# A change to a kernel

A Trainium2 kernel in raw Bass. Each change is traced through the code before it is run; then its result is given, and at the end why.

## The inputs

From the reference program:

~~~python
kernel_name = 'mk_macaron_d2_jaxref_r4_281ae0'
~~~

The reference program's inputs, by name, type and shape:

~~~text
L0_attn_x: float32 [16, 512, 256]
L0_attn_Wqkv: float32 [3, 768, 256]
L0_attn_bqkv: float32 [3, 768]
L0_attn_Wout: float32 [3, 256, 256]
L0_attn_bout: float32 [3, 256]
L0_ffn_W_up: float32 [1024, 256]
L0_ffn_W_down: float32 [256, 1024]
L0_ffn_W_q: float32 [512, 256]
L0_ffn_keys: float32 [4, 64, 2, 64]
L0_ffn_down_embed: float32 [1024, 256]
L0_ffn_up_embed: float32 [1024, 256]
L1_attn_Wq: float32 [256, 256]
L1_attn_Wk: float32 [256, 256]
L1_attn_Wv: float32 [256, 256]
L1_ffn_W_r: float32 [256, 256]
L1_ffn_W_k: float32 [256, 256]
L1_ffn_W_v: float32 [256, 256]
L1_ffn_mu_r: float32 [256]
L1_ffn_mu_k: float32 [256]
~~~

## The kernel

This version passes the check below. Parts that the changes do not touch are left out, as marked.

~~~python
import itertools
from contextlib import ExitStack
import numpy as np
import concourse.bass as bass
from concourse import mybir
from concourse.alu_op_type import AluOpType as ALU
ACT = mybir.ActivationFunctionType
AX = mybir.AxisListType
F32 = mybir.dt.float32
F32R = mybir.dt.float32r
P = 128
B, S, D = 16, 512, 256
N = B * S
DC = D // P
# ... lines 15 to 17 left out
        self.group, self.step, self.unroll = group + step // unroll if step // unroll else group, step % unroll, unroll
# ... lines 19 to 22 left out
    def exists(self, first=0, last=None):
        if not isinstance(self.group, int):
            return True
        n = self.group * self.unroll + self.step
        return n >= first and (last is None or n < last)
# ... lines 28 to 33 left out
        self.sem, self.marks, self.inc = sem, marks, inc
    def mark(self, instruction, name=None):
        assert name is None or name in self.marks
        instruction.then_inc(self.sem, self.inc)
    def wait(self, engine, turn, name=None, alone=False):
        at = self.marks.index(name) + 1 if name else len(self.marks)
        n = len(self.marks) * self.inc
        engine.wait_ge(self.sem, turn.times(n, at * self.inc))
        if alone:
            engine.nop(nofuse=True)
# ... lines 44 to 57 left out
    def sbuf(self, name, *shape, dt=F32):
        return self.ctx.enter_context(self.nc.sbuf_tensor(f"{self.name}_{name}", [P, *shape], dt))
    def psum(self, name, *shape):
        return self.ctx.enter_context(self.nc.psum_tensor(f"{self.name}_{name}", [P, *shape], F32))
    def sem(self, name):
        return self.ctx.enter_context(self.nc.semaphore(f"{self.name}_{name}"))
    def track(self, name, *marks, inc=1):
        return Track(self.sem(name), *(marks or (name,)), inc=inc)
def matmul_split(pe, out, lhs, rhs, start, stop):
    (lh, ll), (rh, rl) = lhs, rhs
    pe.matmul(out, lh, rl, start=start, stop=False)
    pe.matmul(out, ll, rh, start=False, stop=False)
    return pe.matmul(out, lh, rh, start=False, stop=stop)
class Norm:
    def __init__(self, m, tiles, x_of, half):
        self.tiles, self.x_of, self.half = tiles, x_of, half
        self.bs, self.mv = m.sbuf("bs", 2, tiles, 6), m.sbuf("mv", 2, tiles, 2)
        self.ve, self.rstd = m.sbuf("ve", 2, tiles), m.sbuf("rstd", 2, tiles)
        self.d_ln = m.track("d_ln", "bn", "mv")
        self.g_ln = m.track("g_ln", "ve", "rstd")
        self.d_h = m.track("d_h")
    def statistics(self, dve, t):
        k, x = t.step % 2, self.x_of(t)
        for v in range(self.tiles):
            last = dve.bn_stats(self.bs[:, k, v, :], x[:, v, :])
        self.d_ln.mark(last, "bn")
        self.d_ln.wait(dve, t, "bn", alone=True)
        for v in range(self.tiles):
            last = dve.bn_aggr(self.mv[:, k, v, :], self.bs[:, k, v, :])
        self.d_ln.mark(last, "mv")
    def root(self, pool, t):
        k = t.step % 2
        self.d_ln.wait(pool, t, "mv", alone=True)
        self.g_ln.mark(pool.tensor_scalar(self.ve[:, k, :], self.mv[:, k, :, 1], EPS, None, ALU.add), "ve")
        self.g_ln.wait(pool, t, "ve")
        self.g_ln.mark(pool.tensor_tensor(self.rstd[:, k, :], self.ve[:, k, :],
                                          self.half[:, 0:1].to_broadcast([P, self.tiles]), ALU.pow), "rstd")
    def scale(self, dve, t, h):
        k, x = t.step % 2, self.x_of(t)
        self.g_ln.wait(dve, t, "rstd")
        for v in range(self.tiles):
            last = dve.tensor_scalar(h[:, v, :], x[:, v, :], self.mv[:, k, v, 0:1],
                                     self.rstd[:, k, v:v + 1], ALU.subtract, ALU.mult)
        self.d_h.mark(last)
def slot_wait(e, tracks, t):
    k = len(tracks)
    e.wait_ge(tracks[t.step % k].sem, t.group * (16 * (t.unroll // k)) + 16 * (t.step // k + 1))
def row_tiles(a, t):
    return a[t.rows(S), :].rearrange("(v p) d -> p v d", p=P)
HEADS, KEYS, TOP = 4, 64, 8
# ... lines 108 to 110 left out
V = 2
EC = EXPERTS // P
HALF = EC // 2
def expert_ffn(nc, name, src, dst, w):
    with ExitStack() as ctx:
        m = Memory(nc, ctx, name)
        ws = [m.sbuf(f"ws{k}", DC, 2 * HEADS * KEYS, dt=F32R) for k in "hl"]
# ... lines 118 to 121 left out
        ident, half = m.sbuf("ident", P), m.sbuf("half", 1)
        xt = [m.sbuf(f"xt{k}", V, D) for k in range(4)]
        yt = [m.sbuf(f"yt{k}", V, D) for k in range(2)]
        h = m.sbuf("h", V, D)
        hT = [[m.sbuf(f"hT{r}{k}", DC, V * P, dt=F32R) for k in "hl"] for r in range(4)]
# ... lines 127 to 139 left out
        raw = [q[0][:, n, :] for n in range(2 * DC)]
# ... lines 141 to 147 left out
        s_id, s_q, s_e, s_z, s_fold, s_ws, s_hi, s_lo = (
            m.sem(k) for k in ("s_id", "s_q", "s_e", "s_z", "s_fold", "s_ws", "s_hi", "s_lo"))
        s_ld = [m.track(f"s_ld{k}", inc=16) for k in range(4)]
        s_st = [m.track(f"s_st{k}", inc=16) for k in range(2)]
        norm = Norm(m, V, lambda t: xt[t.step % 4], half)
        shift, a_h = m.sbuf("shift", 2, 2, V), m.track("a_h")
        g_shift = m.track("g_shift", "product", "shift")
        t_hT, a_hT, d_hT = m.track("t_hT"), m.track("a_hT"), m.track("d_hT")
        t_sim = m.track("t_sim", "0", "1")
        a_sim = m.track("a_sim", "0", "1")
        parts = [f"{v}{hd}" for v in range(V) for hd in range(HEADS)]
# ... lines 159 to 174 left out
        d_out = m.track("d_out", "0", "1")
        count, unroll = N // (V * P), 16
        rows = lambda a, t: a[t.rows(V * P), :].rearrange("(v p) d -> p v d", p=P)
        first, end = Turn(0, 0, unroll), Turn(count // unroll - 1, unroll - 1, unroll)
        with nc.Block() as block:
            @block.sync
            def _(sp):
                def load(t):
                    k = t.step % 4
                    sp.dma_start(xt[k][:], rows(src, t)).then_inc(s_ld[k].sem, 16)
                def store(t):
                    k = t.step % 2
                    d_out.wait(sp, t, "1")
                    sp.dma_start(rows(dst, t), yt[k][:]).then_inc(s_st[k].sem, 16)
# ... lines 189 to 195 left out
                for n, (k, t, c) in enumerate(split):
                    sp.dma_start(raw[n], w[k][c * P:(c + 1) * P, :]).then_inc(s_raw[n], 16)
# ... lines 198 to 202 left out
                def step(t):
                    if (t - 1).exists():
                        store(t - 1)
                    if (t + 3).exists(last=count):
                        load(t + 3)
                turns(sp, count, unroll, step)
                store(end)
                for k in range(2):
                    sp.wait_ge(s_st[k].sem, 16 * (count // 2))
            @block.gpsimd
            def _(pool):
# ... lines 214 to 230 left out
                def summed(t, v, k):
                    a_silu.wait(pool, t, f"back{v}" if k else f"front{v}")
# ... lines 233 to 238 left out
                def clamps(t, v):
                    d_mask.wait(pool, t, f"{v}tail")
                    g_tail.wait(pool, t, f"scale{v}")
                    g_tail.mark(pool.tensor_tensor(u8[:, v], u8[:, v], tail[:, v], ALU.mult), f"use{v}")
                def root(t):
                    k = t.step % 2
                    norm.root(pool, t)
                    norm.g_ln.wait(pool, t, "rstd")
                    g_shift.mark(pool.tensor_tensor(shift[:, k, 0, :], norm.mv[:, k, :, 0], norm.rstd[:, k, :], ALU.mult), "product")
                    g_shift.wait(pool, t, "product", alone=True)
                    g_shift.mark(pool.tensor_scalar(shift[:, k, 1, :], shift[:, k, 0, :], -1.0, None, ALU.mult), "shift")
                pool.wait_ge(s_z, 2)
# ... lines 251 to 283 left out
            def _(pe):
                def turn_h(t):
                    a_h.wait(pe, t)
# ... lines 287 to 293 left out
                def similar(t, v):
                    if v == 0:
                        a_hT.wait(pe, t)
# ... lines 297 to 339 left out
                def dense(t, v):
                    if v:
                        d_out.wait(pe, t, "0")
                    else:
                        a_hid.wait(pe, t, "3")
                        if (t - 1).exists():
                            d_out.wait(pe, t - 1, "1")
# ... lines 347 to 360 left out
                pe.wait_ge(s_id, 16)
# ... lines 362 to 365 left out
                pe.wait_ge(s_lo, DC)
# ... lines 367 to 369 left out
                pe.wait_ge(s_lo, 2 * DC)
# ... lines 371 to 406 left out
            def _(act):
                def normed(t):
                    k = t.step % 2
                    g_shift.wait(act, t)
                    slot_wait(act, s_ld, t)
                    if (t - 1).exists():
                        t_hT.wait(act, t - 1)
                    for v in range(V):
                        last = act.activation(h[:, v, :], xt[t.step % 4][:, v, :], ACT.Identity,
                                              bias=shift[:, k, 1, v:v + 1], scale=norm.rstd[:, k, v:v + 1])
                    a_h.mark(last)
                def turn_h(t):
                    t_hT.wait(act, t)
                    a_hT.mark(act.copy(hT[t.step % 4][0][:].rearrange("p c n -> p (c n)"), p_sim[:]))
# ... lines 421 to 433 left out
                def exps(t, v, heads):
                    d_top.wait(act, t, f"negm{v}")
                    for hd in heads:
                        g_grid.wait(act, t, f"{v}{hd}")
                        a_exp.mark(act.activation(grid[v][:, hd, :], grid[v][:, hd, :], ACT.Exp,
                                                  bias=negm[:, v, hd:hd + 1]), f"{v}{hd}")
                def turned(t, v, k):
                    t_wT.wait(act, t, f"{v}{k}")
                    if (t - 1).exists():
                        t_out.wait(act, t - 1, str(v))
                    a_wT.mark(act.copy(wT[v][:, k * HALF:(k + 1) * HALF, :], p_wT[:]), f"{v}{k}")
# ... lines 445 to 471 left out
                def upper(n):
                    k, t, c = split[n]
                    act.wait_ge(s_raw[n], 16)
                    act.copy(t[0][:, c, :], raw[n]).then_inc(s_hi, 1)
# ... lines 476 to 478 left out
                act.copy(ws[0][:].rearrange("p c n -> p (c n)"), p_dot[:]).then_inc(s_ws, 1)
# ... lines 480 to 514 left out
            def _(dve):
                def front(t):
                    slot_wait(dve, s_ld, t)
                    norm.statistics(dve, t)
                def turned(t):
                    a_hT.wait(dve, t)
                    x = hT[t.step % 4]
                    d_hT.mark(dve.tensor_tensor(x[1][:].rearrange("p c n -> p (c n)"), p_sim[:],
                                                x[0][:].rearrange("p c n -> p (c n)").bitcast(F32),
                                                ALU.subtract))
                def maxes(t, v, picks):
                    if picks[0] == 0:
                        a_sim.wait(dve, t, str(v), alone=True)
# ... lines 528 to 537 left out
                def best(t, v):
                    g_cand.wait(dve, t, str(v), alone=True)
                    if (t - 1).exists():
                        a_te.wait(dve, t - 1, str(v), alone=True)
# ... lines 542 to 549 left out
                def inverse(t, v):
                    a_te.wait(dve, t, str(v))
                    d_rz.mark(dve.tensor_reduce(z[:, v, :], te[:, v, :, 0:TOP], AX.X, ALU.add), f"z{v}")
                    d_rz.wait(dve, t, f"z{v}")
                    d_rz.mark(dve.reciprocal(rz[:, v, :], z[:, v, :]), f"rz{v}")
                def mask(t, v, hd):
# ... lines 556 to 564 left out
                    d_mask.mark(dve.scalar_tensor_tensor(out=p_u[:], in0=grid[v][:, hd, :],
                                                         scalar=te[:, v, hd, TOP - 1:TOP], in1=p_dot[:],
                                                         op0=ALU.is_ge, op1=ALU.mult), f"{v}{hd}")
                def weigh(t, v, hd):
# ... lines 569 to 571 left out
                    d_mul.mark(dve.scalar_tensor_tensor(out=q[v][:, hd, :], in0=p_u[:],
                                                        scalar=rz[:, v, hd:hd + 1], in1=grid[v][:, hd, :],
                                                        op0=ALU.mult, op1=ALU.mult), f"{v}{hd}")
                def tail_dots(t, v):
                    for hd in range(HEADS):
                        last = dve.scalar_tensor_tensor(
                            out=u8[:, v, hd, :], in0=te[:, v, hd, TOP:], scalar=te[:, v, hd, TOP - 1:TOP],
                            in1=p_dot[:, EXPERTS - 1:EXPERTS].to_broadcast([P, TOP]), op0=ALU.is_ge, op1=ALU.mult)
                    d_mask.mark(last, f"{v}tail")
                def output(t, v):
                    t_out.wait(dve, t, str(v))
                    if v == 0 and (t - 2).exists():
                        slot_wait(dve, s_st, t - 2)
                    d_out.mark(dve.scalar_tensor_tensor(
                        out=yt[t.step % 2][:, v, :], in0=p_y[:, v, :], scalar=0.5,
                        in1=xt[t.step % 4][:, v, :], op0=ALU.mult, op1=ALU.add), str(v))
                def lower(n):
                    k, t, c = split[n]
                    dve.wait_ge(s_hi, n + 1)
                    dve.tensor_tensor(t[1][:, c, :], raw[n], t[0][:, c, :].bitcast(F32), ALU.subtract).then_inc(s_lo, 1)
                dve.memset(kt, 0.0).then_inc(s_z, 1)
                dve.memset(half[:], -0.5).then_inc(s_z, 1)
                front(first)
                turned(first)
                dve.wait_ge(s_ws, 1)
                dve.tensor_tensor(ws[1][:].rearrange("p c n -> p (c n)"), p_dot[:],
                                  ws[0][:].rearrange("p c n -> p (c n)").bitcast(F32), ALU.subtract).then_inc(s_ws, 1)
                lower(0)
                lower(1)
                front(first + 1)
                maxes(first, 0, range(3 * HEADS))
                best(first, 0)
                lower(2)
                lower(3)
                maxes(first, 1, range(3 * HEADS))
                best(first, 1)
                front(first + 2)
                turned(first + 1)
                inverse(first, 0)
                def step(t):
                    before, after, later = (t - 1).exists(), (t + 1).exists(last=count), (t + 2).exists(last=count)
                    for v in range(V):
                        mask(t, v, 0)
                        if before:
                            output(t - 1, v)
                        weigh(t, v, 0)
                        if after:
                            maxes(t + 1, v, range(0, 3))
                        mask(t, v, 1)
                        if after:
                            maxes(t + 1, v, range(3, 5))
                        weigh(t, v, 1)
                        if after:
                            maxes(t + 1, v, range(5, 8))
                        mask(t, v, 2)
                        if after:
                            maxes(t + 1, v, range(8, 10))
                        weigh(t, v, 2)
                        if after:
                            maxes(t + 1, v, range(10, 12))
                        mask(t, v, 3)
                        tail_dots(t, v)
                        weigh(t, v, 3)
                        if after:
                            best(t + 1, v)
                        if v == 0:
                            inverse(t, 1)
                    if later:
                        turned(t + 2)
                    if (t + 3).exists(last=count):
                        front(t + 3)
                    if after:
                        inverse(t + 1, 0)
                turns(dve, count, unroll, step)
                output(end, 0)
                output(end, 1)
def channel_mix(nc, name, src, dst, w):
# ... lines 649 to 826 stand in the diff
SEGS = S // P
BRANCH_WEIGHT = float(np.float32(1) / np.float32(3))
def dilated_attention(nc, name, src, dst, w):
    with ExitStack() as ctx:
        m = Memory(nc, ctx, name)
        UR = BR * SEGS
        QUAD = 4
        ROWS = 8
        AHEAD = SEGS + 1
        EARLY = SEGS - 1
        wq, wk, wv = ([[m.sbuf(f"w{n}{br}{k}", DC, D, dt=F32R) for k in "hl"] for br in range(BR)] for n in "qkv")
        wo = m.sbuf("wo", BR, DC, D)
        bq, bk, bv = (m.sbuf(k, BR, DC) for k in ("bq", "bk", "bv"))
        par, qs = m.sbuf("par", 2), m.sbuf("qs", 2)
        bqs = m.sbuf("bqs", 2, BR, DC)
        spread = m.sbuf("spread", DC, P)
        bvr = m.sbuf("bvr", BR, DC, P)
        bo, bos = m.sbuf("bo", BR, D), m.sbuf("bos", 3, D)
        ident, half = m.sbuf("ident", P), m.sbuf("half", 1)
        xt = [m.sbuf(f"xt{k}", SEGS, D) for k in range(2)]
        xb = [m.sbuf(f"xb{k}", SEGS, D) for k in range(2)]
        yt = [m.sbuf(f"yt{k}", SEGS, D) for k in range(2)]
        h = m.sbuf("h", SEGS, D)
        hT = [[m.sbuf(f"hT{r}{k}", DC, S, dt=F32R) for k in "hl"] for r in range(2)]
        qz = [m.sbuf(f"qz{br}", DC, 2, S) for br in range(BR)]
        kT = [m.sbuf(f"kT{br}", DC, S) for br in range(BR)]
        va = [m.sbuf(f"va{br}", SEGS, MH // 2, 4, HD) for br in range(BR)]
        mneg = m.sbuf("mneg", QUAD, QUAD)
        z = [m.sbuf(f"z{k}", QUAD, QUAD) for k in range(2)]
        rz = m.sbuf("rz", SLOT)
        rzT = m.sbuf("rzT", P)
        ex = [m.sbuf(f"ex{k}", QUAD, QUAD, P) for k in range(2)]
        exT = [m.sbuf(f"exT{k}", QUAD, QUAD, P) for k in range(2)]
        rep = m.sbuf("rep", DC, P)
        raw = [ex[n // 2][:].rearrange("p i n q -> p (i n q)")[:, n % 2 * BR * DC * D:(n % 2 + 1) * BR * DC * D]
               .rearrange("p (r c d) -> p r c d", r=BR, c=DC) for n in range(3)]
        split = (("aq", wq), ("ak", wk), ("av", wv))
        oT = [[m.sbuf(f"oT{r}{br}", DC, S) for br in range(BR)] for r in range(2)]
# ... lines 865 to 868 left out
        p_v, p_rep = p_vr[:, 0, :], p_vr[:, 1, :].rearrange("p (c n) -> p c n", c=DC)
        p_o = p_ox[:, 0, :].rearrange("p (c n) -> p c n", c=DC)
        p_y, p_h = p_ox[:, 1, 0:P], p_ox[:, 1, P:2 * P]
        s_w, s_id, s_c, s_b = m.sem("s_w"), m.sem("s_id"), m.sem("s_c"), m.sem("s_b")
        rows, units = B, B * UR
        s_raw = [m.sem(f"s_raw{n}") for n in range(3)]
        s_hi, s_lo, s_p = m.sem("s_hi"), m.sem("s_lo"), m.sem("s_p")
        SETUP = 4
        quads = [str(b) for b in range(QUAD)]
        s_ld = [m.track(f"s_ld{k}", inc=16) for k in range(2)]
        s_st = [m.track(f"s_st{k}", inc=16) for k in range(2)]
        norm = Norm(m, SEGS, lambda r: xt[r.step % 2], half)
        g_xb = m.track("g_xb")
        parts = [str(b) for b in range(UR)]
        t_hT, d_hi, d_hT = (m.track(k, *parts) for k in ("t_hT", "d_hi", "d_hT"))
        t_qk, a_qk, t_v, a_v = (m.track(k) for k in ("t_qk", "a_qk", "t_v", "a_v"))
# ... lines 885 to 887 left out
        t_y, d_y = m.track("t_y", *parts), m.track("d_y", *parts)
        row_of = lambda t: Turn(t.group, t.step // UR, ROWS)
        ur_of = lambda t: t.step % UR
        first_unit, first_row = Turn(0, 0, ROWS * UR), Turn(0, 0, ROWS)
        last_unit = Turn(units // (ROWS * UR) - 1, ROWS * UR - 1, ROWS * UR)
        last_row = Turn(rows // ROWS - 1, ROWS - 1, ROWS)
# ... lines 894 to 911 left out
        with nc.Block() as block:
            @block.sync
            def _(sp):
                def load(r):
                    sp.dma_start(xt[r.step % 2][:], row_tiles(src, r)).then_inc(s_ld[r.step % 2].sem, 16)
                load(first_row)
                sp.dma_start(ident[:], w["ident"]).then_inc(s_id, 16)
                for n, (k, t) in enumerate(split):
                    sp.dma_start(raw[n], w[k].rearrange("r (c p) d -> p r c d", p=P)).then_inc(s_raw[n], 16)
                for t, k in ((bq, "abq"), (bk, "abk"), (bv, "abv"), (par, "parity")):
                    sp.dma_start(t[:], w[k]).then_inc(s_p, 16)
                load(first_row + 1)
                sp.dma_start(spread[0:SLOT], w["spread"]).then_inc(s_w, 16)
                sp.dma_start(bo[:].rearrange("p r d -> p (r d)"),
                             w["abo"].rearrange("(o r) d -> o (r d)", o=1).to_broadcast([P, BR * D])).then_inc(s_w, 16)
                sp.dma_start(wo[:], w["ao"].rearrange("r (c p) d -> p r c d", p=P)).then_inc(s_w, 16)
                def store(r):
                    d_y.wait(sp, r)
                    sp.dma_start(row_tiles(dst, r), yt[r.step % 2][:]).then_inc(s_st[r.step % 2].sem, 16)
                def step(r):
                    if (r + 2).exists(last=rows):
                        norm.d_h.wait(sp, r)
                        g_xb.wait(sp, r)
                        load(r + 2)
                    if (r - 1).exists():
                        store(r - 1)
                turns(sp, rows, ROWS, step)
                store(last_row)
                for k in range(2):
                    sp.wait_ge(s_st[k].sem, 16 * (rows // 2))
            @block.gpsimd
            def _(pool):
                pool.wait_ge(s_c, 1)
                def biased(r):
                    slot_wait(pool, s_ld, r)
                    if (r - 2).exists():
                        d_y.wait(pool, r - 2)
                    for v in range(SEGS):
                        last = pool.tensor_tensor(xb[r.step % 2][:, v, :], xt[r.step % 2][:, v, :], bos[:, 2, :], ALU.add)
                    g_xb.mark(last)
                def scale(r):
                    k = r.step % 2
                    norm.g_ln.wait(pool, r, "rstd", alone=True)
                    if (r - 1).exists():
                        t_hT.wait(pool, r - 1, "7", alone=True)
# ... lines 957 to 965 left out
                def step(t):
                    u, r = ur_of(t), row_of(t)
                    if u == 2 and (r + 2).exists(last=rows):
                        norm.root(pool, r + 2)
                        scale(r + 2)
                    if u == 7 and (r + 1).exists(last=rows):
                        biased(r + 1)
                turns(pool, units, ROWS * UR, step)
            @block.tensor
            def _(pe):
                pe.wait_ge(s_id, 16)
                def turn_h(r, b):
                    norm.d_h.wait(pe, r)
                    v, c = b // DC, b % DC
                    t_hT.mark(pe.transpose(p_h, h[:, v, c * P:(c + 1) * P], ident[:]), str(b))
# ... lines 981 to 1057 left out
                norm.d_h.wait(pe, first_row)
# ... lines 1059 to 1061 left out
                pe.wait_ge(s_lo, 3 * BR)
                for j in range(SEGS):
# ... lines 1064 to 1066 left out
                    if j == 1:
                        norm.d_h.wait(pe, first_row + 1)
# ... lines 1069 to 1073 left out
                pe.wait_ge(s_w, 16 * 3)
# ... lines 1075 to 1121 left out
            def _(act):
                def project(t):
# ... lines 1124 to 1126 left out
                    if j < DC:
                        for e in range(2):
                            last = act.activation(placed(qz[br][:, c, e, :], br), natural(p_pr[:], br), ACT.Identity,
                                                  bias=bqs[:, e, br, c:c + 1], scale=qs[:, e:e + 1])
                    else:
                        last = act.activation(placed(kT[br][:, c, :], br), natural(p_pr[:], br), ACT.Identity,
                                              bias=bk[:, br, c:c + 1])
                    a_qk.mark(last)
                def value(t):
                    br, j = ur_of(t) // SEGS, t.step % SEGS
                    t_v.wait(act, t)
                    a_v.mark(act.copy(va[br][:, j, :, 0:4:3, :], p_v.rearrange("p (h two d) -> p h two d", two=2, d=HD)))
                def exps(t, quads):
                    if quads[0] == 0 and (t - 2).exists():
                        t_ex.wait(act, t - 2, "3")
                    for i in quads:
                        d_max.wait(act, t, str(i))
                        for n in range(QUAD):
                            last = act.activation(ex[t.step % 2][:, i, n, :], p_s[i][:, n, :], ACT.Exp,
                                                  bias=mneg[:, i, n:n + 1], accum_out=z[t.step % 2][:, i, n:n + 1])
# ... lines 1147 to 1152 left out
                for n, (k, t) in enumerate(split):
                    act.wait_ge(s_raw[n], 16)
                    for br in range(BR):
                        act.copy(t[br][0][:], raw[n][:, br]).then_inc(s_hi, 1)
                for c in range(DC):
                    t_hT.wait(act, first_row, str((c + 1) * SEGS - 1))
                    act.copy(hT[0][0][:, c, :].rearrange("p (v n) -> p v n", n=P), p_s[c][:]).then_inc(d_hi.sem, SEGS)
# ... lines 1160 to 1177 left out
            def _(dve):
                dve.memset(half[:], -0.5).then_inc(s_c, 1)
# ... lines 1180 to 1183 left out
                def turn_h(r, b):
                    v, c = b // DC, b % DC
                    t_hT.wait(dve, r, str(b))
                    hi, lo = (x[:, c, v * P:(v + 1) * P] for x in hT[r.step % 2])
                    d_hi.mark(dve.tensor_copy(hi, p_h), str(b))
                    d_hi.wait(dve, r, str(b))
                    d_hT.mark(dve.tensor_tensor(lo, p_h, hi.bitcast(F32), ALU.subtract), str(b))
# ... lines 1191 to 1193 left out
                def turned(t, i):
                    t_ex.wait(dve, t, str(i))
                    if i == 0 and (t - 2).exists():
                        t_av.wait(dve, t - 2)
                    d_ex.mark(dve.tensor_copy(exT[t.step % 2][:, i, :, :], p_e[i][:]), str(i))
# ... lines 1199 to 1218 left out
                def put_out(r, b):
                    v, cols = b // 2, slice(b % 2 * P, (b % 2 + 1) * P)
                    t_y.wait(dve, r, str(b))
                    if b == 0:
                        g_xb.wait(dve, r)
                        if (r - 2).exists():
                            slot_wait(dve, s_st, r - 2)
                    d_y.mark(dve.scalar_tensor_tensor(out=yt[r.step % 2][:, v, cols], in0=p_y, scalar=BRANCH_WEIGHT,
                                                      in1=xb[r.step % 2][:, v, cols], op0=ALU.mult, op1=ALU.add), str(b))
                def evict(t):
                    u, r = ur_of(t), row_of(t)
                    next_row, part = part_of(t)
                    if next_row.exists(last=rows):
                        t_hT.wait(dve, next_row, str(part))
# ... lines 1233 to 1240 left out
                def statistics(r):
                    slot_wait(dve, s_ld, r)
                    norm.statistics(dve, r)
                def half_statistics(r, k):
                    slot_wait(dve, s_ld, r)
# ... lines 1246 to 1249 left out
                def means(r):
                    norm.d_ln.wait(dve, r, "bn", alone=True)
# ... lines 1252 to 1254 left out
                def lower(n):
                    dve.wait_ge(s_raw[n], 16)
                    for br in range(BR):
                        dve.wait_ge(s_hi, BR * n + br + 1)
                        dve.tensor_tensor(split[n][1][br][1][:], raw[n][:, br], split[n][1][br][0][:].bitcast(F32),
                                          ALU.subtract).then_inc(s_lo, 1)
# ... lines 1261 to 1264 left out
                dve.tensor_scalar(qs[:], par[:], HD ** -0.5, None, ALU.mult).then_inc(s_c, 1)
# ... lines 1266 to 1272 left out
                for c in range(DC):
                    d_hi.wait(dve, first_row, str((c + 1) * SEGS - 1))
                    hi, lo = (x[:, c, :].rearrange("p (v n) -> p v n", n=P) for x in hT[0])
                    dve.tensor_tensor(lo, p_s[c][:], hi.bitcast(F32), ALU.subtract).then_inc(d_hT.sem, SEGS)
                statistics(first_row + 1)
                t_hT.wait(dve, first_row + 1, str(SEGS - 1))
                hi, lo = (x[:, :, 0:2 * P].rearrange("p c (v n) -> p v c n", n=P) for x in hT[1])
# ... lines 1280 to 1283 left out
                for b in range(SEGS, UR - EARLY):
                    v, c = b // DC, b % DC
                    t_hT.wait(dve, first_row + 1, str(b))
                    hi, lo = (x[:, c, v * P:(v + 1) * P] for x in hT[1])
# ... lines 1288 to 1328 left out
NB = S // P
MASK = 2.0 ** 100
def batch_attention(nc, name, src, dst, w):
    with ExitStack() as ctx:
        m = Memory(nc, ctx, name)
        G, GB = 8, 2
        RING = 4
        AT = 6
        LATE = 4
# ... lines 1338 to 1342 left out
        ident, half = m.sbuf("ident", P), m.sbuf("half", 1)
# ... lines 1344 to 1346 left out
        xt = []
        norm = Norm(m, NB, lambda t: xt[t.step % 3], half)
        with ExitStack() as early:
# ... lines 1350 to 1354 left out
            wq, wk = ([e.sbuf(f"w{n}{k}", DC, D, dt=F32R) for k in "hl"] for n in "qk")
            e.sbuf("gap", DC, D)
            hT_lo = [e.sbuf(f"hT{k}l", DC, S, dt=F32R) for k in range(LATE)]
            wv = [e.sbuf(f"wv{k}", DC, D, dt=F32R) for k in "hl"]
        v_all = m.sbuf("v_all", B, NB, D)
        at = [m.sbuf(f"at{j}", B, P) for j in range(AT)]
        yt = [m.sbuf(f"yt{k}", GB, D) for k in range(2)]
        p_s = m.psum("p_s", B, P)
        p_o = m.psum("p_o", RING, GB, D)
        raw = [k_all[:, B - 1 - n, :, 0:D] for n in range(3)]
        hT = [(hT_hi[b], hT_lo[b % LATE]) for b in range(B)]
        p_tr, p_q = (p_s[:, 8 * k:8 * k + 8].rearrange("p (c x) s -> p c (x s)", c=DC) for k in range(2))
        p_k = p_o[:, 0:2].rearrange("p r g d -> p r (g d)")
        p_vs = [p_o[:, 2 * k:2 * k + 2].rearrange("p r g d -> p (r g) d") for k in (1, 0)]
        s_c, s_id, s_z = m.sem("s_c"), m.sem("s_id"), m.sem("s_z")
        s_w, s_hi, s_lo = m.sem("s_w"), m.sem("s_hi"), m.sem("s_lo")
        s_ld = [m.track(f"s_ld{k}", inc=16) for k in range(3)]
# ... lines 1372 to 1374 left out
        t_hT, a_hT, d_hT = m.track("t_hT"), m.track("a_hT"), m.track("d_hT")
        t_q, t_k, t_v = m.track("t_q"), m.track("t_k"), m.track("t_v")
        a_q, a_k = m.track("a_q", "row", "block"), m.track("a_k")
# ... lines 1378 to 1386 left out
        at_ = lambda n: Turn(0, n, 64)
# ... lines 1388 to 1399 left out
                def load(n):
                    sp.dma_start(xt[n % 3][:], row_tiles(src, Turn(0, n, 64))).then_inc(s_ld[n % 3].sem, 16)
# ... lines 1402 to 1448 left out
                def turn_h(n):
                    norm.d_h.wait(pe, at_(n))
                    if n:
                        d_hT.wait(pe, at_(n - 1))
                    for v in range(NB):
                        for c in range(DC):
                            last = pe.transpose(p_tr[:, c, v * P:(v + 1) * P], h[:, v, c * P:(c + 1) * P], ident[:])
                    t_hT.mark(last)
# ... lines 1457 to 1566 left out
                def turned(n):
                    t_hT.wait(act, at_(n))
                    a_hT.mark(act.copy(hT[n][0][:], p_tr))
                def weight(n, hi):
                    act.wait_ge(s_w, 16 * 3)
                    act.copy(hi[:], raw[n]).then_inc(s_hi, 1)
# ... lines 1573 to 1630 left out
                def front(n):
                    t = at_(n)
                    slot_wait(dve, s_ld, t)
                    norm.statistics(dve, t)
                    if n:
                        t_hT.wait(dve, at_(n - 1))
                    norm.scale(dve, t, h)
                def weight(n, ws):
                    dve.wait_ge(s_hi, n + 1)
                    dve.tensor_tensor(ws[1][:], raw[n], ws[0][:].bitcast(F32), ALU.subtract).then_inc(s_lo, 1)
                def turned(n):
                    a_hT.wait(dve, at_(n))
                    d_hT.mark(dve.tensor_tensor(hT[n][1][:], p_tr, hT[n][0][:].bitcast(F32), ALU.subtract))
# ... lines 1644 to 1697 left out
                def output(qb, some):
                    for g in some:
                        n = group_of[qb, g]
                        t_o.wait(dve, at_(n))
                        dve.wait_ge(s_x[n % 2], 16 * (n // 2 + 1))
                        if n >= 2:
                            dve.wait_ge(s_y[n % 2], 16 * (n // 2))
                        d_y.mark(dve.tensor_tensor(yt[n % 2][:], p_o[:, n % RING], xo[n % 2][:], ALU.add))
# ... lines 1706 to 1728 left out
    src = x
    for n, (stage, name) in enumerate(stages):
        dst = out if n == len(stages) - 1 else nc.dram_tensor(f"x_{name}", (N, D), F32, kind="Internal").ap()
        stage(nc, name, src, dst, w)
        src = dst
# ... lines 1734 to 1738 left out
    qkv, bias = i["L0_attn_Wqkv"][:BR], i["L0_attn_bqkv"][:BR]
# ... lines 1740 to 1771 left out
~~~

## The check

Each version is built for the chip and then run in the instruction-level simulator with its race detector on. The run must end, and the outputs must be finite and agree with the reference within bounds. A version can fail by a data race, a semaphore race, a deadlock, NaN or inf, wrong values, a read of memory that it has not written, or a refusal by the build. The simulator fills memory that was never written with NaN and refuses most reads of bytes that still belong to an earlier tile.

## Change 1, to the kernel above

~~~diff
--- before.py
+++ after.py
@@ -649,178 +649,251 @@
     with ExitStack() as ctx:
         m = Memory(nc, ctx, name)
         T = S // P
-        wr, wk, wv = (m.sbuf(k, DC, D) for k in ("wr", "wk", "wv"))
-        mu = m.sbuf("mu", 2, DC)
+        wr, wk = ([m.sbuf(f"w{n}{k}", DC, D, dt=F32R) for k in "hl"] for n in "rk")
+        raw = [m.sbuf(f"raw{n}", DC, D) for n in range(2)]
+        wv = m.sbuf("wv", DC, D)
+        mu, rest = m.sbuf("mu", 2, DC), m.sbuf("rest", 2, DC)
         ident, half = m.sbuf("ident", P), m.sbuf("half", 1)
-        xt = [m.sbuf(f"xt{k}", T, D) for k in range(4)]
+        xt = [m.sbuf(f"xt{k}", T, D) for k in range(5)]
         yt = [m.sbuf(f"yt{k}", T, D) for k in range(2)]
         h = m.sbuf("h", T, D)
-        hT = m.sbuf("hT", DC, 1 + S)
-        diff = m.sbuf("diff", DC, S)
-        xr, xk = ([m.sbuf(f"{n}{k}", DC, S) for k in range(2)] for n in ("xr", "xk"))
-        rs, ks, rk = m.sbuf("rs", T, D), m.sbuf("ks", DC, S), m.sbuf("rk", T, D)
+        shift = m.sbuf("shift", 2, 2, T)
+        old = [m.sbuf(f"old{n}", DC, S) for n in "kr"]
+        mix = [[m.sbuf(f"x{n}{k}", DC, S) for k in range(2)] for n in "kr"]
+        parts = [[[m.sbuf(f"x{n}{k}{p}", DC, S, dt=F32R) for p in "hl"] for k in range(2)] for n in "kr"]
+        relu = m.sbuf("relu", DC, S)
+        ks = [m.sbuf(f"ks{k}", DC, S) for k in range(2)]
+        rs = [m.sbuf(f"rs{k}", T, D) for k in range(2)]
+        rk = m.sbuf("rk", T, D)
         p_tr, p_k = m.psum("p_tr", DC, S), m.psum("p_k", DC, S)
         p_r, p_v = m.psum("p_r", T, D), m.psum("p_v", T, D)
-        s_w, s_id, s_z = m.sem("s_w"), m.sem("s_id"), m.sem("s_z")
-        s_ld = [m.track(f"s_ld{k}", inc=16) for k in range(4)]
+        s_w, s_mu, s_id, s_z = m.sem("s_w"), m.sem("s_mu"), m.sem("s_id"), m.sem("s_z")
+        s_hi, s_lo = m.sem("s_hi"), m.sem("s_lo")
+        s_ld = [m.track(f"s_ld{k}", inc=16) for k in range(5)]
         s_st = [m.track(f"s_st{k}", inc=16) for k in range(2)]
-        norm = Norm(m, T, lambda t: xt[t.step % 4], half)
-        t_hT, a_hT = m.track("t_hT"), m.track("a_hT")
-        d_mix = m.track("d_mix", "diff", "xk", "xr")
+        norm = Norm(m, T, lambda t: xt[t.step % 5], half)
+        g_shift = m.track("g_shift", "product", "shift")
+        a_h, t_hT = m.track("a_h"), m.track("t_hT")
+        a_old, d_mix = m.track("a_old", "k", "r"), m.track("d_mix", "k", "r")
+        a_mix, g_mix = m.track("a_mix", "k", "r"), m.track("g_mix", "k", "r")
         t_k, t_r, t_v = m.track("t_k"), m.track("t_r"), m.track("t_v")
-        a_k = m.track("a_k", "relu", "square")
+        a_relu, d_ks = m.track("a_relu"), m.track("d_ks")
         a_r = m.track("a_r")
         d_out = m.track("d_out", "rk", "y")
-        count, unroll = B, 8
+        at_ = lambda n: Turn(0, n, 64)
         with nc.Block() as block:
             @block.sync
             def _(sp):
-                def load(t):
-                    sp.dma_start(xt[t.step % 4][:], row_tiles(src, t)).then_inc(s_ld[t.step % 4].sem, 16)
-                load(Turn(0, 0, unroll))
+                def load(n):
+                    sp.dma_start(xt[n % 5][:], row_tiles(src, at_(n))).then_inc(s_ld[n % 5].sem, 16)
+                def store(n):
+                    d_out.wait(sp, at_(n), "y")
+                    sp.dma_start(row_tiles(dst, at_(n)), yt[n % 2][:]).then_inc(s_st[n % 2].sem, 16)
+                load(0)
                 sp.dma_start(ident[:], w["ident"]).then_inc(s_id, 16)
-                for t, k in ((wr, "wr"), (wk, "wk"), (wv, "wv")):
-                    sp.dma_start(t[:], w[k].rearrange("(c p) d -> p c d", p=P)).then_inc(s_w, 16)
                 with nc.allow_non_contiguous_dma(reason="256 words, once"):
-                    for n, k in enumerate(("mu_r", "mu_k")):
-                        sp.dma_start(mu[:, n, :], w[k].rearrange("(c p) -> p c", p=P)).then_inc(s_w, 16)
-                def store(t):
-                    d_out.wait(sp, t, "y")
-                    sp.dma_start(row_tiles(dst, t), yt[t.step % 2][:]).then_inc(s_st[t.step % 2].sem, 16)
-                for n in range(1, 3):
-                    load(Turn(0, n, unroll))
-                def step(t):
-                    if (t - 1).exists():
-                        store(t - 1)
-                    if (t + 3).exists(last=count):
-                        load(t + 3)
-                turns(sp, count, unroll, step)
-                store(Turn(0, count - 1, unroll))
+                    for n, k in enumerate(("mu_k", "mu_r")):
+                        sp.dma_start(mu[:, n, :], w[k].rearrange("(c p) -> p c", p=P)).then_inc(s_mu, 16)
+                for n, k in enumerate(("wk", "wr", "wv")):
+                    sp.dma_start((raw + [wv])[n][:], w[k].rearrange("(c p) d -> p c d", p=P)).then_inc(s_w, 16)
+                for n in range(1, 5):
+                    load(n)
+                for n in range(B):
+                    store(n)
+                    if n + 5 < B:
+                        load(n + 5)
                 for k in range(2):
-                    sp.wait_ge(s_st[k].sem, 16 * (count // 2))
+                    sp.wait_ge(s_st[k].sem, 16 * (B // 2))
             @block.gpsimd
             def _(pool):
-                pool.wait_ge(s_z, 2)
-                norm.root(pool, Turn(0, 0, unroll))
-                norm.root(pool, Turn(0, 1, unroll))
-                def step(t):
-                    if (t + 2).exists(last=count):
-                        norm.root(pool, t + 2)
-                turns(pool, count, unroll, step)
+                def root(n):
+                    t, k = at_(n), n % 2
+                    norm.root(pool, t)
+                    norm.g_ln.wait(pool, t, "rstd")
+                    g_shift.mark(pool.tensor_tensor(shift[:, k, 0, :], norm.mv[:, k, :, 0], norm.rstd[:, k, :], ALU.mult), "product")
+                    g_shift.wait(pool, t, "product", alone=True)
+                    g_shift.mark(pool.tensor_scalar(shift[:, k, 1, :], shift[:, k, 0, :], -1.0, None, ALU.mult), "shift")
+                def lower(n, x, mark):
+                    a_mix.wait(pool, at_(n), mark)
+                    if n >= 2:
+                        (t_k if x == 0 else t_r).wait(pool, at_(n - 2))
+                    hi, lo = parts[x][n % 2]
+                    g_mix.mark(pool.tensor_tensor(lo[:], mix[x][n % 2][:], hi[:].bitcast(F32), ALU.subtract), mark)
+                pool.wait_ge(s_z, 1)
+                root(0)
+                root(1)
+                lower(0, 0, "k")
+                lower(0, 1, "r")
+                root(2)
+                for n in range(B):
+                    if n + 1 < B:
+                        lower(n + 1, 0, "k")
+                        lower(n + 1, 1, "r")
+                    if n + 3 < B:
+                        root(n + 3)
             @block.tensor
             def _(pe):
-                pe.wait_ge(s_id, 16)
-                def turn_h(t):
-                    norm.d_h.wait(pe, t)
-                    if (t - 1).exists():
-                        a_hT.wait(pe, t - 1)
+                def turn_h(n):
+                    a_h.wait(pe, at_(n))
+                    if n:
+                        d_mix.wait(pe, at_(n - 1))
                     for v in range(T):
                         for c in range(DC):
                             last = pe.transpose(p_tr[:, c, v * P:(v + 1) * P], h[:, v, c * P:(c + 1) * P], ident[:])
                     t_hT.mark(last)
-                def keys(t):
-                    d_mix.wait(pe, t, "xk")
-                    if (t - 1).exists():
-                        a_k.wait(pe, t - 1, "relu")
+                def keys(n):
+                    if n == 0:
+                        pe.wait_ge(s_lo, 1)
+                    g_mix.wait(pe, at_(n), "k")
+                    if n:
+                        d_ks.wait(pe, at_(n - 1))
                     for i in range(DC):
                         for c in range(DC):
-                            last = pe.matmul(p_k[:, i, :], wk[:, c, i * P:(i + 1) * P], xk[t.step % 2][:, c, :],
-                                             start=c == 0, stop=c == DC - 1)
+                            last = matmul_split(pe, p_k[:, i, :], [a[:, c, i * P:(i + 1) * P] for a in wk],
+                                                [a[:, c, :] for a in parts[0][n % 2]], c == 0, c == DC - 1)
                     t_k.mark(last)
-                def receptance(t):
-                    d_mix.wait(pe, t, "xr")
-                    if (t - 1).exists():
-                        a_r.wait(pe, t - 1)
+                def receptance(n):
+                    if n == 0:
+                        pe.wait_ge(s_lo, 2)
+                    g_mix.wait(pe, at_(n), "r")
+                    if n:
+                        a_r.wait(pe, at_(n - 1))
                     for v in range(T):
                         for c in range(DC):
-                            last = pe.matmul(p_r[:, v, :], xr[t.step % 2][:, c, v * P:(v + 1) * P], wr[:, c, :],
-                                             start=c == 0, stop=c == DC - 1)
+                            last = matmul_split(pe, p_r[:, v, :], [a[:, c, v * P:(v + 1) * P] for a in parts[1][n % 2]],
+                                                [a[:, c, :] for a in wr], c == 0, c == DC - 1)
                     t_r.mark(last)
-                def values(t):
-                    a_k.wait(pe, t, "square")
-                    if (t - 1).exists():
-                        d_out.wait(pe, t - 1, "rk")
+                def values(n):
+                    d_ks.wait(pe, at_(n))
+                    if n:
+                        d_out.wait(pe, at_(n - 1), "rk")
                     for v in range(T):
                         for c in range(DC):
-                            last = pe.matmul(p_v[:, v, :], ks[:, c, v * P:(v + 1) * P], wv[:, c, :],
+                            last = pe.matmul(p_v[:, v, :], ks[n % 2][:, c, v * P:(v + 1) * P], wv[:, c, :],
                                              start=c == 0, stop=c == DC - 1)
                     t_v.mark(last)
-                turn_h(Turn(0, 0, unroll))
-                pe.wait_ge(s_w, 16 * 5)
-                def step(t):
-                    if (t + 1).exists(last=count):
-                        turn_h(t + 1)
-                    keys(t)
-                    receptance(t)
-                    values(t)
-                turns(pe, count, unroll, step)
+                pe.wait_ge(s_id, 16)
+                turn_h(0)
+                turn_h(1)
+                for n in range(B):
+                    keys(n)
+                    if n:
+                        values(n - 1)
+                    receptance(n)
+                    if n + 2 < B:
+                        turn_h(n + 2)
+                values(B - 1)
             @block.scalar
             def _(act):
-                act.wait_ge(s_z, 1)
-                def turned(t):
-                    t_hT.wait(act, t)
-                    if (t - 1).exists():
-                        d_mix.wait(act, t - 1, "xr")
-                    a_hT.mark(act.copy(hT[:, :, 1:], p_tr[:]))
-                turned(Turn(0, 0, unroll))
-                def step(t):
-                    if (t + 1).exists(last=count):
-                        turned(t + 1)
-                    t_k.wait(act, t)
-                    if (t - 1).exists():
-                        t_v.wait(act, t - 1)
-                    a_k.mark(act.activation(ks[:], p_k[:], ACT.Relu), "relu")
-                    a_k.wait(act, t, "relu")
-                    a_k.mark(act.activation(ks[:], ks[:], ACT.Square), "square")
-                    t_r.wait(act, t)
-                    if (t - 1).exists():
-                        d_out.wait(act, t - 1, "rk")
-                    a_r.mark(act.activation(rs[:], p_r[:], ACT.Sigmoid))
-                turns(act, count, unroll, step)
+                def scale(n):
+                    g_shift.wait(act, at_(n))
+                    if n:
+                        t_hT.wait(act, at_(n - 1))
+                    for v in range(T):
+                        last = act.activation(h[:, v, :], xt[n % 5][:, v, :], ACT.Identity,
+                                              bias=shift[:, n % 2, 1, v:v + 1], scale=norm.rstd[:, n % 2, v:v + 1])
+                    a_h.mark(last)
+                def former(n):
+                    t_hT.wait(act, at_(n))
+                    for x, mark in enumerate("kr"):
+                        if n:
+                            d_mix.wait(act, at_(n - 1), mark)
+                        for c in range(DC):
+                            last = act.activation(old[x][:, c, 1:], p_tr[:, c, 0:S - 1], ACT.Copy, scale=rest[:, x, c:c + 1])
+                        a_old.mark(last, mark)
+                def upper(n, x, mark):
+                    d_mix.wait(act, at_(n), mark)
+                    if n >= 2:
+                        (t_k if x == 0 else t_r).wait(act, at_(n - 2))
+                    a_mix.mark(act.copy(parts[x][n % 2][0][:], mix[x][n % 2][:]), mark)
+                def rectify(n):
+                    t_k.wait(act, at_(n))
+                    if n:
+                        d_ks.wait(act, at_(n - 1))
+                    a_relu.mark(act.activation(relu[:], p_k[:], ACT.Relu))
+                def sigmoid(n):
+                    t_r.wait(act, at_(n))
+                    if n >= 2:
+                        d_out.wait(act, at_(n - 2), "rk")
+                    a_r.mark(act.activation(rs[n % 2][:], p_r[:], ACT.Sigmoid))
+                def weight(n, ws):
+                    act.wait_ge(s_w, 16 * 3)
+                    act.copy(ws[0][:], raw[n][:]).then_inc(s_hi, 1)
+                scale(0)
+                weight(0, wk)
+                act.wait_ge(s_z, 5)
+                former(0)
+                scale(1)
+                upper(0, 0, "k")
+                weight(1, wr)
+                upper(0, 1, "r")
+                for n in range(B):
+                    if n + 1 < B:
+                        former(n + 1)
+                    if n:
+                        sigmoid(n - 1)
+                    rectify(n)
+                    if n + 1 < B:
+                        upper(n + 1, 0, "k")
+                        upper(n + 1, 1, "r")
+                    if n + 2 < B:
+                        scale(n + 2)
+                sigmoid(B - 1)
             @block.vector
             def _(dve):
-                dve.memset(hT[:, :, 0:1], 0.0).then_inc(s_z, 1)
                 dve.memset(half[:], -0.5).then_inc(s_z, 1)
-                def mix(t):
-                    a_hT.wait(dve, t)
-                    d_mix.mark(dve.tensor_tensor(diff[:], hT[:, :, 1:], hT[:, :, 0:S], ALU.subtract), "diff")
-                    d_mix.wait(dve, t, "diff")
-                    for n, out, free, mark in ((1, xk, t_k, "xk"), (0, xr, t_r, "xr")):
-                        if (t - 2).exists():
-                            free.wait(dve, t - 2)
+                for x in range(2):
+                    dve.memset(old[x][:, :, 0:1], 0.0).then_inc(s_z, 1)
+                def front(n):
+                    slot_wait(dve, s_ld, at_(n))
+                    if n >= 2:
+                        a_h.wait(dve, at_(n - 2))
+                    norm.statistics(dve, at_(n))
+                def weight(n, ws):
+                    dve.wait_ge(s_hi, n + 1)
+                    dve.tensor_tensor(ws[1][:], raw[n][:], ws[0][:].bitcast(F32), ALU.subtract).then_inc(s_lo, 1)
+                def mixed(n):
+                    for x, mark in enumerate("kr"):
+                        a_old.wait(dve, at_(n), mark)
+                        if n >= 2:
+                            g_mix.wait(dve, at_(n - 2), mark)
                         for c in range(DC):
-                            last = dve.scalar_tensor_tensor(out=out[t.step % 2][:, c, :], in0=diff[:, c, :], scalar=mu[:, n, c:c + 1],
-                                                            in1=hT[:, c, 0:S], op0=ALU.mult, op1=ALU.add)
+                            last = dve.scalar_tensor_tensor(out=mix[x][n % 2][:, c, :], in0=p_tr[:, c, :], scalar=mu[:, x, c:c + 1],
+                                                            in1=old[x][:, c, :], op0=ALU.mult, op1=ALU.add)
                         d_mix.mark(last, mark)
-                def output(t):
-                    t_v.wait(dve, t)
-                    a_r.wait(dve, t)
-                    if (t - 1).exists():
-                        d_out.wait(dve, t - 1, "y")
-                    d_out.mark(dve.tensor_tensor(rk[:], p_v[:], rs[:], ALU.mult), "rk")
-                    d_out.wait(dve, t, "rk")
-                    if (t - 2).exists():
-                        slot_wait(dve, s_st, t - 2)
-                    d_out.mark(dve.scalar_tensor_tensor(
-                        out=yt[t.step % 2][:], in0=rk[:], scalar=0.5, in1=xt[t.step % 4][:],
-                        op0=ALU.mult, op1=ALU.add), "y")
-                def front(t):
-                    slot_wait(dve, s_ld, t)
-                    norm.statistics(dve, t)
-                    if (t - 1).exists():
-                        t_hT.wait(dve, t - 1)
-                    norm.scale(dve, t, h)
-                front(Turn(0, 0, unroll))
-                dve.wait_ge(s_w, 16 * 5)
-                mix(Turn(0, 0, unroll))
-                front(Turn(0, 1, unroll))
-                def step(t):
-                    if (t + 1).exists(last=count):
-                        mix(t + 1)
-                    if (t + 2).exists(last=count):
-                        front(t + 2)
-                    output(t)
-                turns(dve, count, unroll, step)
+                def square(n):
+                    a_relu.wait(dve, at_(n))
+                    if n >= 2:
+                        t_v.wait(dve, at_(n - 2))
+                    d_ks.mark(dve.tensor_tensor(ks[n % 2][:], relu[:], p_k[:], ALU.mult))
+                def output(n):
+                    t_v.wait(dve, at_(n))
+                    a_r.wait(dve, at_(n))
+                    if n:
+                        d_out.wait(dve, at_(n - 1), "y")
+                    d_out.mark(dve.scalar_tensor_tensor(out=rk[:], in0=p_v[:], scalar=0.5, in1=rs[n % 2][:],
+                                                        op0=ALU.mult, op1=ALU.mult), "rk")
+                    d_out.wait(dve, at_(n), "rk")
+                    if n >= 2:
+                        slot_wait(dve, s_st, at_(n - 2))
+                    d_out.mark(dve.tensor_tensor(yt[n % 2][:], rk[:], xt[n % 5][:], ALU.add), "y")
+                front(0)
+                dve.wait_ge(s_mu, 32)
+                dve.tensor_scalar(rest[:], mu[:], -1.0, 1.0, ALU.mult, ALU.add).then_inc(s_z, 2)
+                weight(0, wk)
+                front(1)
+                mixed(0)
+                weight(1, wr)
+                front(2)
+                for n in range(B):
+                    if n + 1 < B:
+                        mixed(n + 1)
+                    square(n)
+                    if n + 3 < B:
+                        front(n + 3)
+                    if n:
+                        output(n - 1)
+                output(B - 1)
 MH, HD = 16, D // 16
 SLOT = 32
 BR = 2
~~~

### Trace

1. The hunk rewrites `channel_mix` only.
   - Memory: `wr`/`wk` become F32R hi/lo pairs fed from `raw`. `rest`, `shift`, `old`, `mix`, `parts`, `relu`, two `ks` and two `rs` are new, `xt` goes to 5 slots, and `hT`/`diff` go.
   - PSUM: `p_tr`, `p_k`, `p_r`, `p_v`, 2 banks each (4 KiB per partition), 8 in all.
   - Semaphores: `s_mu`, `s_hi`, `s_lo`, `g_shift`, `a_h`, `a_old`, `a_mix`, `g_mix`, `a_relu`, `d_ks`. `s_z` now reaches 5.
   - SP: fully unrolled, loads 0..4 first, then `load(n+5)` after `store(n)`.
   - Pool: roots, the shift product, low parts. PE: split matmuls, `values` one row late. ACT: normalisation, shifted copy, high parts, relu, sigmoid. DVE: statistics, mixing, square, output.

2. Space in bytes per partition: weights 8192 + 4096 + 2048, ident 512, xt 20480, yt 8192, h 4096, old 8192, mix 16384, parts 32768, relu 4096, ks 8192, rs 8192, rk 4096. That is about 129.5 KB, well below the 208 KiB usable.

3. Setup counts. DVE gives `s_z` 1 (half), 2 and 3 (column 0 of each `old`), then +2 for `rest`. Pool needs 1, the half memset. ACT needs 5 before `former(0)`, so `rest` and the zero columns exist. `mu` is behind `dve.wait_ge(s_mu, 32)`, two DMAs of 16. ACT `weight` waits `16 * 3` for all three weights. DVE's waits on `s_hi` 1 and 2 follow that, and PE's waits on `s_lo` 1 and 2 carry `wv` transitively. Closed.

4. Loads. `slot_wait` with `Turn(0, n, 64)` gives 16*(n//5+1): n=0 → 16, n=5 → 32, n=15 → 64. Slot 0 gets loads 0, 5, 10, 15, so the count fits. Does load(5) overwrite live data? SP first waits `d_out.wait(sp, at_(n), "y")` for n=0, the last reader of xt[0]; ACT's read precedes it through `a_h`. ACT `scale` has no load wait, but `g_shift` follows `g_ln`, `d_ln` and DVE's `slot_wait`. Closed.

5. Norm buffers, two deep. `front(2)` waits `a_h.wait(dve, at_(0))`. That covers ACT's reads of `shift[:,0]` and `rstd[:,0]`, and Pool's read of `mv`, since `g_shift` came before `a_h`. root(2) comes after front(2)'s "mv". In the Pool chain, `norm.g_ln.wait(pool, t, "rstd")` and `g_shift.wait(..., "product", alone=True)` separate producer from reader. `h` is rewritten only after t_hT(n-1).

6. Startup progress. ACT scale(0), weight(0); PE turn_h(0); DVE weight(0), front(1), then mixed(0), which needs ACT former(0). Former(0) needs only t_hT(0) and `s_z` 5, both given by then. Scale(1) needs root(1), placed before lower(0) on Pool. Upper(0,"k") needs mixed(0). DVE weight(1) needs ACT weight(1), which sits after upper(0,"k"). No cycle.

7. First loop trip and a middle one. PE keys(0), receptance(0), turn_h(2), the last needing scale(2) and mixed(1). ACT trip 0: former(1), rectify(0), upper(1), scale(2); root(2) is already in Pool's prefix. For n=1: PE keys(1) needs d_ks(0), values(0) needs the same, and receptance(1) needs sigmoid(0), placed in ACT trip 1 after former(2). Former(2) needs turn_h(2), issued in PE trip 0. DVE front(5) in trip 2 needs load(5), released by output(0) in trip 1. The last trip, n=15, skips the guarded calls; values(15), sigmoid(15) and output(15) drain. No deadlock appears.

8. SBUF reuse. `mix[x][n%2]` waits g_mix(n-2), which includes ACT's high copy. Both halves of `parts` wait t_k/t_r(n-2). `relu` waits d_ks(n-1), `ks` waits t_v(n-2), `rs` waits d_out(n-2,"rk"), `rk` waits "y" of n-1, and `yt` waits its store. `old` waits d_mix(n-1, mark). All closed.

9. Arithmetic. mix = mu·x[s] + (1−mu)·x[s−1], where the former code had mu·(x[s]−x[s−1]) + x[s−1]. `old[..., 1:]` takes `p_tr[:, c, 0:S-1]`, 511 columns each, and column 0 is zero. relu·p_k is relu². The 0.5 moved into `rk`. Index 0 is k in `mu`, `mix` and `raw`. Values agree.

10. Operands. Each DVE instruction has at most one PSUM tensor input (`p_tr`, `p_k` or `p_v`), the other in SBUF. Pool touches SBUF only. ACT `Copy` takes a `[P, 1]` scale; the Trainium skill gives ACTIVATE such a scale but does not say whether the builder restricts it for Copy. In `p_r`, two 256-column groups share a bank one after another, so the second start clears bits of a finished group only.

11. PSUM handovers. p_k: PE, then ACT through t_k, then DVE through a_relu, then PE through d_ks. p_r: t_r, then a_r. p_v: t_v, then "rk". Each has a single user at a time.

12. p_tr: are ACT and DVE ever in one bank together? ACT's `former(n)` runs x=0 over c=0,1 and marks "k", then runs x=1 over c=0,1, reading `p_tr[:, c, 0:S-1]` again, and marks "r". DVE's `mixed(n)` starts with `a_old.wait(dve, at_(n), mark)` for "k" and reads `in0=p_tr[:, c, :]`.
   - With n=0, a_old=1 releases DVE into bank 0 (c=0) on 128 partitions. ACT has no wait there (`if n:` is false) and goes straight into bank 0 for "r".
   - With n=5, ACT's wait is d_mix(4,"r"). turn_h(5) already required all of d_mix(4), so it orders nothing against mixed(5)'s "k" reads.
   - No semaphore separates ACT's "r" reads from DVE's "k" reads. Only DVE's "r" half, after a_old "r", is ordered.

13. Does a pair of reads count? The Trainium skill's PSUM page says two different engines on one bank × quadrant collide, ScalarE read with VectorE read included, giving `PSUM_COLLISION` and mostly wrong read data. Both streams are about 512 elements long, so overlap is the expected timing, at row 0 and in later rows. A detector looking only at conflicting bytes with a write would stay silent; that is the remaining doubt.

14. Weighing: counts, reuse, progress, values and space hold. The one fault found is the unordered ACT/DVE read pair on p_tr's banks, met first in row 0 right after a_old's "k". It falls under a PSUM bank conflict. The forecast is a failure there, with real weight left for a check that lets two reads pass.

Verdict before the run: it fails with a data race (chance of passing: 42 in 100).

### Result

The version failed with a data race.

~~~text
PsumBankConflict: PSUM bank conflict (core 0): DVE READ(c1_p_tr) and the earlier Activation READ(c1_p_tr) both use PSUM bank 0, partitions 0-31, and nothing orders them: the earlier instruction is Activation instruction #5018 and engine DVE is only synchronized with Activation instructions through #5017.
Prior Instruction I-50284 : ACT Activation out=[dt.float32@c1_oldr_set+1:[[1024, 128], [1, 511]]] in=[dt.float32@c1_p_tr_set:[[1024, 128], [1, 511]], 0, dt.float32@c1_rest_set+2:[[4, 128], [1, 1]], 0] func=ActivationFunctionType.Copy 
Current Instruction I-50700 : DVE TensorScalarPtr wait:S[c1_a_old]>=1 out=[dt.float32@c1_xk0_set:[[1024, 128], [1, 512]]] in=[dt.float32@c1_p_tr_set:[[1024, 128], [1, 512]], dt.float32@c1_mu_set:[[4, 128], [1, 1]], dt.float32@c1_oldk_set:[[1024, 128], [1, 512]]] op0=AluOpType.mult reverse0=False op1=AluOpType.add reverse1=False apply_transpose=False is_tensor_scalar_addr=False is_scalar_tensor_tensor=True is_tensor_tensor_scan=False negate_second_output=False 
~~~

## Trying a fix

Step 12 of the trace found this fault. Activation #5018 is `former`'s "r" read of `p_tr` (output `oldr`), while DVE's wait `a_old>=1` in `mixed` covers only the "k" reads, through #5017. DVE's first read must wait for mark "r".

~~~diff
--- before.py
+++ after.py
@@ -855,5 +855,5 @@
                 def mixed(n):
                     for x, mark in enumerate("kr"):
-                        a_old.wait(dve, at_(n), mark)
+                        a_old.wait(dve, at_(n), "r")
                         if n >= 2:
                             g_mix.wait(dve, at_(n - 2), mark)
~~~

The first wait in `mixed(n)` now needs a count of 2n+2, so both ACT passes over `p_tr` end before DVE reads either bank. `former(n)` waits only for `t_hT` of n and `d_mix` of n-1, so no cycle forms. The next `a_old` increment comes after `d_mix` of n. No buffer or mark is added. The remaining risk is a second fault, in later rows or in values, that the early stop hid. Chance of passing: 88 in 100.

The patched version passed the check.

The pass confirms that waiting for "r" orders all ACT reads of `p_tr` before DVE's, with no deadlock, race or wrong value behind it; the patched version was not run on a chip. The patch cures the fault. It gives up all overlap of DVE's "k" half with ACT's "r" pass, also where the two would be in different banks, which the rule allows. No wait uses mark "k" of `a_old` now, and the second trip's wait repeats the first.

## Why change 1 failed

The deciding rule, stated by the message and by the Trainium skill's PSUM page, is that two engines may not access one bank × quadrant at the same time, reads against reads included. By that page a chip raises `PSUM_COLLISION` if the reads overlap, and colliding readers mostly get wrong data; the failing version on a chip is not run. Before the change ACT alone read `p_tr`, copying it to `hT`, and DVE mixed from `hT` in SBUF.

The trace in hindsight. Step 12 decided it, and its account of the unordered pair holds. The result settles step 13's doubt about a detector that "would stay silent": this one reports two reads with no write. The patched version, which keeps the `ACT.Copy` with a `[P, 1]` scale, also settles step 10's doubt whether the builder restricts that operand. Step 13's "overlap is the expected timing" is an estimate that no run measured. The space sum recounts to 129536 bytes, and the load counts to 16, 32 and 64.

To carry over. When a change lets two engines both read one PSUM tile and splits the handover mark, check that after each mark the first engine does not access the banks that the mark hands over until the second engine's reads are done, not merely that one of its outputs is ready; two reads of one bank × quadrant still need an order.
